# A change to a kernel

A Trainium2 kernel in raw Bass. Each change is traced through the code before it is run; then its result is given, and at the end why.

## The inputs

The reference program's inputs, by name, type and shape:

~~~text
x: float32 [8, 256, 128]
cond_8: float32 [8, 8]
L0_cond_weight: float32 [8, 128, 128]
L0_cond_mask: float32 [128, 128]
L0_cond_bias: float32 [128]
L0_ffn_gate_w: float32 [128, 8]
L0_ffn_Wg: float32 [8, 128, 352]
L0_ffn_Wu: float32 [8, 128, 352]
L0_ffn_Wd: float32 [8, 352, 128]
L0_ffn_Sg: float32 [128, 176]
L0_ffn_Su: float32 [128, 176]
L0_ffn_Sd: float32 [176, 128]
L1_cond_skill_gate: float32 [8, 128, 512]
L1_cond_skill_up: float32 [8, 128, 512]
L1_cond_skill_down: float32 [8, 512, 128]
L1_cond_shared_gate: float32 [128, 512]
L1_cond_shared_up: float32 [128, 512]
L1_cond_shared_down: float32 [512, 128]
L1_ffn_in_proj_w: float32 [384, 128]
L1_ffn_in_proj_b: float32 [384]
L1_ffn_out_proj_w: float32 [128, 128]
L1_ffn_out_proj_b: float32 [128]
L1_ffn_ln1_g: float32 [128]
L1_ffn_ln1_b: float32 [128]
L1_ffn_ln2_g: float32 [128]
L1_ffn_ln2_b: float32 [128]
L1_ffn_wg: float32 [128, 8]
L1_ffn_w1: float32 [8, 128, 512]
L1_ffn_b1: float32 [8, 512]
L1_ffn_w2: float32 [8, 512, 128]
L1_ffn_b2: float32 [8, 128]
~~~

## The kernel

This version passes the check below. Parts that the changes do not touch are left out, as marked.

~~~python
from contextlib import ExitStack
import concourse.bass as bass
from concourse import mybir
import numpy as np
ALU = mybir.AluOpType
ACT = mybir.ActivationFunctionType
AX = mybir.AxisListType
F32 = mybir.dt.float32
F32R = mybir.dt.float32r
F16 = mybir.dt.float16
BF16 = mybir.dt.bfloat16
I32 = mybir.dt.int32
U32 = mybir.dt.uint32
P = 128
B, N, D = 8, 256, 128
T = B * N
NT = T // P
E = 8
F0 = 352
FS = 176
SC = FS // 2
F1 = 512
C1 = F1 // P
C2 = 512 // P
H, HD = 4, 32
G, GN = 16, 16
CAP = T // E
SLOT_TILES = 2 * T // P + E
BIG = 3.0e38
EPS = 1e-5
SKILL_SCALE = 1.0 / 12.0
BLK = 4
NB = NT // BLK
CONST = {}
_at = 0
for _name, _width in (("ident", P), ("iota", P), ("before", P), ("row_before", P), ("row_same", P),
                      ("row_same_before", P), ("mask", P), ("token", NT), ("tile_start", SLOT_TILES),
# ... lines 38 to 40 left out
CONST_W = _at
# ... lines 42 to 45 left out
    def put(name, a):
        c[:, CONST[name][0]:CONST[name][1]] = a
# ... lines 48 to 62 left out
def block_kernel(nc, xT_d, x_d, cond_d, cw_d, cmask_d, cbias_d, vecs_d, const_d, gate_d, wgu_d, wd_d,
                 sgu_d, sd_d, wexp_d, wsh_d, w1_d, w2_d, b1_d, b2_d, wqkv_d, wo_d, bqkv_d, wg_d, cols1_d, out_d):
    with ExitStack() as ctx:
        def sb(name, shape, dt=F32):
            return ctx.enter_context(nc.sbuf_tensor(name, shape, dt))
        def sem(name):
            return ctx.enter_context(nc.semaphore(name))
        bank = [ctx.enter_context(nc.psum_tensor(f"bank{i}", [P, 512], F32)) for i in range(8)]
        h0_rows = nc.dram_tensor("h0_rows", [T, D], F32, kind="Internal").ap()
        y_rows = nc.dram_tensor("y_rows", [SLOT_TILES * P, D], F32, kind="Internal").ap()
        x1_rows = nc.dram_tensor("x1_rows", [T, D], F32, kind="Internal").ap()
# ... lines 74 to 90 left out
        wo = sb("wo", [P, D])
        bqkv = sb("bqkv", [P, 3])
        wg = sb("wg", [P, E])
        def K(name):
            return const[:, CONST[name][0]:CONST[name][1]]
# ... lines 96 to 104 left out
        t8 = sb("t8", [P, NT, E])
# ... lines 106 to 116 left out
        Q = sb("Q", [P, NT, E])
# ... lines 118 to 157 left out
        zT = xT
# ... lines 159 to 174 left out
        def batches(buffer):
            return buffer.rearrange("p (a j d) -> p a j d", a=2, j=BLK)
        att = batches(wk[0][:, 0:1024])
        attT = wk[1][:, 0:1024].rearrange("p (a n) -> p a n", a=2)
# ... lines 179 to 190 left out
        y1T = cw[:, :, :, :].rearrange("p a e d -> p (a e) d")
        lg1 = lg
        e1 = lgb
        oh1 = oh[0]
        oh1b = sb("oh1b", [P, G, E], BF16)
        rowm = {n: sb(n + "_b", [P, P], BF16) for n in ("row_before", "row_same", "row_same_before")}
        tsum = sb("tsum", [P, E])
        tsum_b = sb("tsum_b", [P, G, E], BF16)
        exb = sb("exb", [P, G, E], BF16)
        gk = sb("gk", [P, G, E])
        sm1 = sb("sm1", [P, 6, G])
        gkT = sb("gkT", [P, P])
# ... lines 203 to 207 left out
        with ExitStack() as tiles_ctx:
            wgu = tiles_ctx.enter_context(nc.sbuf_tensor("wgu", [P, E * 2 * F0], F32))
            wd = tiles_ctx.enter_context(nc.sbuf_tensor("wd", [P, E, 3, D], F32))
        with ExitStack() as gemma_ctx:
            w_hi, w_lo = ([gemma_ctx.enter_context(nc.sbuf_tensor(f"w_{part}{k}", [P, 2 * F1], F32R)) for k in range(3)]
                          for part in ("hi", "lo"))
            x1T_hi, x1T_lo = (gemma_ctx.enter_context(nc.sbuf_tensor(f"x1T_{part}", [P, 2, N], F32R))
                              for part in ("hi", "lo"))
        x1g = sb("x1g", [P, G, D])
        cblk = sb("cblk", [P, G, D])
# ... lines 218 to 258 left out
        s_AT, s_ae, s_Y, s_res, s_YT, s_yT = (
            sem(n) for n in ("att_turned", "attT_ready", "proj_product", "residual_ready",
                             "y1_turned", "y1T_ready"))
# ... lines 262 to 265 left out
        s_l1, s_gap1, s_e1, s_oh1, s_loc, s_gk, s_gkp, s_gkT, s_bp, s_base = (
            sem(n) for n in ("moe_logits", "moe_gap", "moe_exp", "moe_onehot", "moe_location",
                             "moe_gates", "gates_turned", "gatesT_ready", "bias_product",
                             "base_ready"))
        s_x1g, s_cblk, s_ym, s_fo, s_lgc, s_part, s_psum = (
            sem(n) for n in ("x1_grouped_in", "cblk_ready", "moe_product", "final_ready",
                             "moe_logits_copied", "moe_parts_ready", "moe_parts_summed"))
        s_fst = [sem(f"out_stored{i}") for i in range(2)]
        group = lambda ap, g: ap[:, P * g:P * g + P]
        block = ctx.enter_context(nc.Block())
        @block.sync
        def _(sp):
# ... lines 278 to 299 left out
            sp.dma_start(wqkv[:], wqkv_d).then_inc(s_attw, 16)
            sp.dma_start(wo[:], wo_d).then_inc(s_attw, 16)
            sp.dma_start(bqkv[:], bqkv_d).then_inc(s_attw, 16)
            sp.dma_start(wg[:], wg_d).then_inc(s_attw, 16)
# ... lines 304 to 313 left out
            def store_x1(b, par):
                sp.wait_ge(s_x1, b + 1)
                sp.dma_start(x1_rows[bass.ds(b * N, N), :].rearrange("(t p) d -> p t d", p=P),
                             x1t[:, par]).then_inc(s_x1st, 16)
            def load_gate_up(b, k):
                e = sp.value_load(cix[0:1, k, bass.ds(b, 1)], min_val=0, max_val=E - 1)
                sp.wait_ge(s_wlo[k], b)
                sp.dma_start(wk[k][:, 0:2 * F1], wexp_d[bass.ds(e, 1), :, 0:2 * F1].rearrange("a p n -> (a p) n")).then_inc(s_wk[k], 16)
            def load_down(b, k):
                e = sp.value_load(cix[0:1, k, bass.ds(b, 1)], min_val=0, max_val=E - 1)
                sp.wait_ge(s_dn, b * 6 - 6 + 2 * (k + 1))
                sp.dma_start(wk[k][:, 2 * F1:], wexp_d[bass.ds(e, 1), :, 2 * F1:].rearrange("a p n -> (a p) n")).then_inc(s_wd[k], 16)
            def row_traffic(b, par):
                load_gate_up(b, 0)
                load_gate_up(b, 1)
                load_down(b, 0)
                store_x1(b, par)
                load_down(b, 1)
# ... lines 332 to 352 left out
        def _(pool):
            nc.gpsimd.memset(hid[:], 0.0).then_inc(s_hpad, 1)
            pool.wait_ge(s_const, 16)
            nc.gpsimd.tensor_copy(before_b[:], K("before")).then_inc(s_castb, 1)
            nc.gpsimd.tensor_copy(ones_b[:], K("ones")).then_inc(s_castb, 1)
            nc.gpsimd.tensor_copy(ident_b[:], K("ident")).then_inc(s_castb, 1)
            nc.gpsimd.tensor_copy(mask_b[:], K("mask").unsqueeze(1).broadcast_to([P, H, P])).then_inc(s_castb, 1)
            for n in rowm:
                nc.gpsimd.tensor_copy(rowm[n][:], K(n)).then_inc(s_castb, 1)
            pool.wait_ge(s_sh, 48)
            def shared_xs(blk):
                pool.wait_ge(s_sde, blk + 1)
                t = xs[:, BLK * blk:BLK * blk + BLK]
                nc.gpsimd.tensor_tensor(t, sdn[:, BLK * (blk % 2):BLK * (blk % 2) + BLK], t, ALU.add).then_inc(s_xs, 1)
# ... lines 367 to 392 left out
            for b in range(B):
# ... lines 394 to 407 left out
                if b == B - 1:
                    pool.wait_ge(s_cge, 1)
                    pool.wait_ge(s_gu1, 6 * B)
                    nc.gpsimd.tensor_tensor(cblk[:], c_ge[:].unsqueeze(1).broadcast_to([P, G, D]),
                                            K("own_group").unsqueeze(2).broadcast_to([P, G, D]),
                                            ALU.mult).then_inc(s_cblk, 1)
            chain = [0]
            def link(ins):
                chain[0] += 1
                ins.then_inc(s_pool, 1)
                pool.wait_ge(s_pool, chain[0])
            def newton_steps(q):
                w, z, v = rs1[:, q % 2], newton[:, q % 2], var_e[:, q % 2]
                for _ in range(3):
                    link(nc.gpsimd.tensor_tensor(z, w, w, ALU.mult))
                    link(nc.gpsimd.tensor_tensor(z, z, v, ALU.mult))
                    link(nc.gpsimd.tensor_scalar(z, z, -0.5, 1.5, ALU.mult, ALU.add))
                    link(nc.gpsimd.tensor_tensor(w, w, z, ALU.mult))
            def rows(vec):
                return vec.unsqueeze(1).broadcast_to([P, BLK, D])
            def scale_and_shift(q):
                newton_steps(q)
                link(nc.gpsimd.tensor_tensor(shift1[:, q % 2], mv1[:, q % 2, :, 0], rs1[:, q % 2], ALU.mult))
                return nc.gpsimd.tensor_scalar(shift1[:, q % 2], shift1[:, q % 2], -1.0, None, ALU.mult)
# ... lines 432 to 436 left out
                    nc.gpsimd.tensor_tensor(x1g[:], x1g[:], n2_bc.unsqueeze(1).broadcast_to([P, G, D]), ALU.add).then_inc(s_xb, 1)
            for g in range(1, G, 2):
                pool.wait_ge(s_part, E // 2 * (g + 1))
                t = part[:, g % 4 - 1:g % 4 + 1]
                link(nc.gpsimd.tensor_tensor(t[:, :, 0:2], t[:, :, 0:2], t[:, :, 2:4], ALU.add))
                nc.gpsimd.tensor_tensor(t[:, :, 0], t[:, :, 0], t[:, :, 1], ALU.add).then_inc(s_psum, 1)
                if g % BLK == 1 and g > BLK:
                    q = g // BLK - 1
                    pool.wait_ge(s_seed2, q + 1)
                    scale_and_shift(q).then_inc(s_rs2, 1)
                if g % BLK == 3 and g > BLK:
                    q = g // BLK - 1
                    pool.wait_ge(s_nr2, BLK * (q + 1))
                    link(nc.gpsimd.tensor_tensor(nrg2[:, q % 2], nrm2[:, q % 2], rows(g2_bc), ALU.mult))
# ... lines 451 to 456 left out
        def _(act):
# ... lines 458 to 464 left out
            def shared_down_copy(blk):
                act.wait_ge(s_sdp, blk + 1)
                if blk >= 2:
                    act.wait_ge(s_xs, blk - 1)
                nc.scalar.activation(sdn[:, BLK * (blk % 2):BLK * (blk % 2) + BLK],
                                     bank[5][:].rearrange("p (t d) -> p t d", t=BLK), ACT.Copy).then_inc(s_sde, 1)
            for n in range(2 * NB):
                act.wait_ge(s_sgp, n + 1)
                if n >= 2:
                    act.wait_ge(s_sact, n - 1)
                nc.scalar.activation(sgl[:, n % 2], bank[n % 2][0:SC, :], ACT.Silu).then_inc(s_ssl, 1)
                nc.scalar.activation(sul[:, n % 2], bank[2 + n % 2][0:SC, :], ACT.Copy).then_inc(s_ssu, 1)
                if n == 3:
                    act.wait_ge(s_h0st, 16 * NB)
# ... lines 479 to 484 left out
            act.wait_ge(s_w12p, 1)
            nc.scalar.activation(W12[:, 0:512], bank[2][:], ACT.Copy).then_inc(s_w12, 1)
            def silu(j, r, ring):
                act.wait_ge(s_G, j + 1)
                if ring:
                    act.wait_ge(s_hm, j - 1)
                nc.scalar.activation(slu[:, r], bank[2 * r][:, 0:F0], ACT.Silu).then_inc(s_sl, 1)
            def hidT_copy(j, r, ring):
                act.wait_ge(s_H, j + 1)
                if ring:
                    act.wait_ge(s_D, j - 1)
                nc.scalar.activation(hidT[:, r], bank[4 + r][:, 0:3 * P], ACT.Copy).then_inc(s_he, 1)
            silu(0, 0, False)
            silu(1, 1, False)
            hidT_copy(0, 0, False)
            silu(2, 0, True)
            hidT_copy(1, 1, False)
            silu(3, 1, True)
            hidT_copy(2, 0, True)
# ... lines 504 to 508 left out
            def x1T_copy(b, par):
                act.wait_ge(s_x1p, b + 1)
                nc.scalar.activation(x1T_hi[:, par], bank[6 + par][:, 0:N], ACT.Copy).then_inc(s_x1T, 1)
            def split_hi(b, k, raw, first=False):
                act.wait_ge(s_wk[k] if k < 2 else s_wsh, 16 * b + 16)
                if not first:
                    act.wait_ge(s_gu1, b * 6 - 6 + 2 * (k + 1))
                nc.scalar.activation(w_hi[k][:], raw[:, 0:2 * F1], ACT.Copy).then_inc(s_whi[k], 1)
            def gelu(b, hh, ring):
                act.wait_ge(s_gu1, b * 6 + (hh + 1))
                if ring:
                    act.wait_ge(s_m1, b * 6 + (hh - 1))
                nc.scalar.activation(gl[:, hh % 2], bank[hh % 2][:], ACT.Gelu_apprx_tanh).then_inc(s_gl, 1)
            def z_copy(b):
                act.wait_ge(s_dn, b * 6 + 6)
                nc.scalar.activation(zT[:].rearrange("p (g l n) -> p g l n", g=G, l=B)[:, :, bass.ds(b, 1), :].rearrange("p g a n -> p g (a n)"),
                                     bank[4][:, 0:N].rearrange("p (g n) -> p g n", g=G), ACT.Copy).then_inc(s_z, 1)
            def act_row(b, par, first=False, last=False):
                for hh in range(6):
                    gelu(b, hh, not (first and hh < 2))
                    if hh == 0 and not first:
                        z_copy(b - 1)
                    if hh == 2 and not last:
                        split_hi(b + 1, 0, wk[0])
                    if hh == 4 and not last:
                        x1T_copy(b + 1, 1 - par)
                        split_hi(b + 1, 1, wk[1])
# ... lines 536 to 538 left out
            act.wait_ge(s_w12p, 2)
            nc.scalar.activation(W12[:, 512:1024], bank[3][:], ACT.Copy).then_inc(s_w12, 1)
            nc.scalar.activation(warm[:], cbias[:], ACT.Gelu_apprx_tanh)
            x1T_copy(0, 0)
            act.wait_ge(s_c2p, 1)
            nc.scalar.activation(c_ge[:], bank[5][:, 0:P], ACT.Copy).then_inc(s_cge, 1)
            act_row(0, 0, first=True)
            act_row(1, 1)
# ... lines 547 to 559 left out
                for h in range(2):
                    a = HD * h
                    nc.scalar.activation(
                        kz[a:a + HD, BLK * blk:BLK * blk + BLK, h, :],
                        bank[2 * (blk % 2) + 1][a:a + HD, :].rearrange("p (g k) -> p g k", g=BLK),
                        ACT.Identity, bias=bqkv[a:a + HD, 1:2]).then_inc(s_ka, 1)
            for i in range(G + 7):
                if i < G:
                    act.wait_ge(s_nm, i + 1)
                    if i >= 2:
                        act.wait_ge(s_PT, i - 1)
                        act.wait_ge(s_rd, i - 1)
                    for h in range(H):
# ... lines 573 to 575 left out
                if i % BLK == 2 and i >= 6 and (i - 6) // BLK < NB:
                    q = (i - 6) // BLK
                    act.wait_ge(s_AT, q + 1)
                    if q >= 2:
                        act.wait_ge(s_Y, q - 1)
                    nc.scalar.activation(attT[:, q % 2], bank[5][:], ACT.Copy).then_inc(s_ae, 1)
                if i % BLK == 0 and i >= 8:
                    q = (i - 8) // BLK
                    if q < NB - 1:
                        act.wait_ge(s_rs1, q + 1)
                    if q >= 2:
                        act.wait_ge(s_YT, q - 1)
                    for j in range(BLK if q < NB - 1 else 0):
                        nc.scalar.activation(nrm[:, q % 2, j], res[:, q % 2, j], ACT.Identity,
                                             bias=shift1[:, q % 2, j:j + 1], scale=rs1[:, q % 2, j:j + 1]).then_inc(s_nr1, 1)
                if i % BLK == 1 and i >= 9:
                    q = (i - 9) // BLK
                    act.wait_ge(s_YT, q + 1)
                    nc.scalar.activation(y1T[:, BLK * q:BLK * q + BLK], bank[7][:].rearrange("p (g k) -> p g k", g=BLK),
                                         ACT.Identity, bias=cols1[:, 1:2], scale=cols1[:, 0:1]).then_inc(s_yT, 1)
            act.wait_ge(s_gap1, 1)
            nc.scalar.activation(e1[:], t8[:], ACT.Exp).then_inc(s_e1, 1)
            act.wait_ge(s_gkp, 1)
            nc.scalar.activation(gkT[:], bank[5][:, 0:P], ACT.Copy).then_inc(s_gkT, 1)
            def normalise2(q):
                act.wait_ge(s_rs2, q + 1)
                if q >= 2:
                    act.wait_ge(s_fo, q - 1)
                for j in range(BLK):
                    nc.scalar.activation(nrm2[:, q % 2, j], macc[:, q % 2, j], ACT.Identity,
                                         bias=shift1[:, q % 2, j:j + 1], scale=rs1[:, q % 2, j:j + 1]).then_inc(s_nr2, 1)
            for blk in range(NB):
                act.wait_ge(s_bp, blk + 1)
                nc.scalar.activation(base[:, BLK * blk:BLK * blk + BLK],
                                     bank[4 + blk][:].rearrange("p (g d) -> p g d", g=BLK), ACT.Copy).then_inc(s_base, 1)
            act.wait_ge(s_gk, 1)
            for g in range(G):
                act.wait_ge(s_ym, g + 1)
                if g >= 4:
                    act.wait_ge(s_acc, g - 3)
                for e in range(E // 2):
                    nc.scalar.activation(part[:, g % 4, e], bank[2 * (g % 4) + 1][:, D * e:D * e + D], ACT.Copy,
                                         scale=gk[:, g, E // 2 + e:E // 2 + e + 1]).then_inc(s_part, 1)
                if g % BLK == 3 and g > BLK:
                    normalise2(g // BLK - 1)
        @block.tensor
        def _(pe):
            ident = K("ident")
            mm = nc.tensor.matmul
            pe.wait_ge(s_xT, 16)
            def logits(blk):
                pe.wait_ge(s_h0, blk + 1)
                for t in range(BLK * blk, BLK * blk + BLK):
                    last = mm(bank[4][:, E * t:E * t + E], h0T[:, P * t:P * t + P], gate_w[:], start=True, stop=True)
                last.then_inc(s_lgp, 1)
# ... lines 631 to 651 left out
            def prefixes():
                pe.wait_ge(s_castb, 4 + len(rowm))
                pe.wait_ge(s_taken, 1)
                mm(bank[4][:, 128:256], before_b[:], taken[:].rearrange("p t e -> p (t e)"), start=True, stop=True)
                mm(bank[4][:, 256:384], ones_b[:], taken[:].rearrange("p t e -> p (t e)"),
                   start=True, stop=True).then_inc(s_pre, 1)
            def shared_gu(n):
                blk, c = n // 2, n % 2
                if n >= 2:
                    pe.wait_ge(s_ssl, n - 1)
                    pe.wait_ge(s_ssu, n - 1)
                for i in range(2):
                    last = mm(bank[2 * i + c][0:SC, :], sgu[:, FS * i + SC * c:FS * i + SC * c + SC],
                              h0T[:, 512 * blk:512 * blk + 512], start=True, stop=True)
                last.then_inc(s_sgp, 1)
            def shared_down(blk):
                pe.wait_ge(s_sact, 2 * blk + 2)
                if blk >= 1:
                    pe.wait_ge(s_sde, blk)
                for i in range(BLK):
                    for c in range(2):
                        last = mm(bank[5][:, P * i:P * i + P], sact[:, blk % 2, c, P * i:P * i + P],
                                  sd[:, c], start=(c == 0), stop=(c == 1))
                last.then_inc(s_sdp, 1)
            def slot_table():
                pe.wait_ge(s_onehot, 1)
                for i in range(2 * NT):
                    last = mm(bank[4][:, 384:384 + SLOT_TILES], ohlo[:, i, :], ohhi[:, i], start=(i == 0), stop=(i == 2 * NT - 1))
                last.then_inc(s_tab, 1)
# ... lines 681 to 690 left out
            def turn_x(j, r4, ring):
                pe.wait_ge(s_xg[r4], (j // 4 + 1) * 16 if isinstance(j, int) else 16 * 0 + turn_x.count)
                if ring:
                    pe.wait_ge(s_xe, j)
                pe.transpose(bank[6][:, 0:P], xg[:, r4], ident).then_inc(s_X, 1)
            def expert_of(j):
                return pe.value_load(eslot[0:1, j:j + 1] if isinstance(j, int) else eslot[0:1, bass.ds(j, 1)],
                                     min_val=0, max_val=E - 1)
            def gate_up(j, r, ring, e):
                pe.wait_ge(s_xe, j + 1)
                if ring:
                    pe.wait_ge(s_hm, j - 1)
                mm(bank[2 * r][:, 0:F0], xgT[:, r], wgu[:, bass.ds(e * (2 * F0), F0)], start=True, stop=True)
                mm(bank[2 * r + 1][:, 0:F0], xgT[:, r], wgu[:, bass.ds(e * (2 * F0) + F0, F0)],
                   start=True, stop=True).then_inc(s_G, 1)
            def turn_hid(j, r, ring):
                pe.wait_ge(s_hm, j + 1)
                if ring:
                    pe.wait_ge(s_he, j - 1)
                for c in range(3):
                    last = pe.transpose(bank[4 + r][:, P * c:P * c + P], hid[:, r, P * c:P * c + P], ident)
                last.then_inc(s_H, 1)
            def down(j, r, ring, e):
                pe.wait_ge(s_he, j + 1)
                if ring:
                    pe.wait_ge(s_ye, j)
                for c in range(3):
                    last = mm(bank[7][:, 0:P], hidT[:, r, P * c:P * c + P],
                              wd[:, bass.ds(e, 1), c, :].rearrange("p a d -> p (a d)"), start=(c == 0), stop=(c == 2))
                last.then_inc(s_D, 1)
            def fold(half):
                for e in range(4 * half, 4 * half + 4):
                    for c in range(C2):
                        last = mm(bank[2 + half][:, P * (e % 4):P * (e % 4) + P], w12in[:, 0, e, c],
                                  w12in[:, 1, e, c], start=(c == 0), stop=(c == C2 - 1))
                last.then_inc(s_w12p, 1)
# ... lines 727 to 772 left out
            def turn_x1(b, par):
                pe.wait_ge(s_x1, b + 1)
                for i in range(2):
                    last = pe.transpose(bank[6 + par][:, P * i:P * i + P], x1t[:, par, i], ident)
                last.then_inc(s_x1p, 1)
            def weights(k):
                return wk[k] if k < 2 else wsh
            def gemma_gu(b, par, hh, ring):
# ... lines 781 to 787 left out
                for i in range(2):
                    for c in range(2):
                        a = F1 * i + P * (2 * q + c)
                        o = bank[2 * i + hh % 2][:, N * c:N * c + N]
                        mm(o, w_hi[k][:, a:a + P], x1T_hi[:, par], start=True, stop=False)
                        mm(o, w_hi[k][:, a:a + P], x1T_lo[:, par], start=False, stop=False)
                        last = mm(o, w_lo[k][:, a:a + P], x1T_hi[:, par], start=False, stop=True)
                last.then_inc(s_gu1, 1)
            def gemma_down(b, hh, first):
# ... lines 797 to 807 left out
                last.then_inc(s_dn, 1)
            def pe_row(b, par, first=False, last=False):
                for hh in range(6):
                    gemma_gu(b, par, hh, not (first and hh < 2))
                    if hh > 0:
                        gemma_down(b, hh - 1, first)
                    elif not first:
                        gemma_down(b - 1, 5, False)
                    if hh == 4 and not last:
                        turn_x1(b + 1, 1 - par)
# ... lines 818 to 828 left out
            pe_row(B - 1, 1, last=True)
            gemma_down(B - 1, 5, False)
            pe.wait_ge(s_attw, 80)
            pe.wait_ge(s_z, B)
            for blk in range(NB):
# ... lines 834 to 838 left out
                for i in range(2):
                    last = mm(bank[2 * (blk % 2) + i][:], wqkv[:, D * i:D * i + D], zT[:, 512 * blk:512 * blk + 512],
                              start=True, stop=True)
                last.then_inc(s_qkp, 1)
                for j in range(BLK):
                    last = mm(bank[4 + blk % 2][:, P * j:P * j + P], group(zT, BLK * blk + j), wqkv[:, 2 * D:3 * D],
                              start=True, stop=True)
                last.then_inc(s_V, 1)
            pe.wait_ge(s_qk, NB)
            pe.wait_ge(s_kk, 2 * NB)
            pe.wait_ge(s_ka, 2 * NB)
            pe.wait_ge(s_vv, NB)
            for i in range(G + 7):
                g = i
                if g < G:
                    if g >= 2:
                        pe.wait_ge(s_pr, H * (g - 1))
                    mm(bank[g % 2][:], group(qT, g), kz[:, g].rearrange("p h k -> p (h k)"), start=True, stop=False)
                    mm(bank[g % 2][:], ident_b[:], mask_b[:].rearrange("p h k -> p (h k)"),
                       start=False, stop=True).then_inc(s_S, 1)
                g = i - 1
                if 0 <= g < G:
# ... lines 861 to 863 left out
                    for h in range(H):
                        last = pe.transpose(bank[2 + g % 2][:, P * h:P * h + P], pr[:, g % 2, h], ident)
                    last.then_inc(s_PT, 1)
                g = i - 2
# ... lines 868 to 875 left out
                if i % BLK == 2 and i >= 6 and (i - 6) // BLK < NB:
                    q = (i - 6) // BLK
                    pe.wait_ge(s_att, BLK * (q + 1))
                    if q >= 1:
                        pe.wait_ge(s_ae, q)
                    for j in range(BLK):
                        last = pe.transpose(bank[5][:, P * j:P * j + P], att[:, q % 2, j], ident)
                    last.then_inc(s_AT, 1)
                if i % BLK == 3 and i >= 7:
                    q = (i - 7) // BLK
                    pe.wait_ge(s_ae, q + 1)
                    if q >= 1:
                        pe.wait_ge(s_res, q)
                    for j in range(BLK):
                        o = bank[6][:, P * j:P * j + P]
                        mm(o, group(zT, BLK * q + j), ident, start=True, stop=False)
                        last = mm(o, attT[:, q % 2, P * j:P * j + P], wo[:], start=False, stop=True)
                    last.then_inc(s_Y, 1)
                if i % BLK == 1 and i >= 9:
                    q = (i - 9) // BLK
                    if q < NB - 1:
                        pe.wait_ge(s_nr1, BLK * (q + 1))
                    else:
                        pe.wait_ge(s_nr1v, 1)
                    if q >= 1:
                        pe.wait_ge(s_lgc, q)
                    for j in range(BLK):
                        last = pe.transpose(bank[7][:, P * j:P * j + P], nrm[:, q % 2, j], ident)
                    last.then_inc(s_YT, 1)
                if i % BLK == 2 and i >= 10:
                    q = (i - 10) // BLK
                    pe.wait_ge(s_yT, q + 1)
                    for g in range(BLK * q, BLK * q + BLK):
                        last = mm(bank[7][:, E * (g % BLK):E * (g % BLK) + E], y1T[:, g], wg[:], start=True, stop=True)
                    last.then_inc(s_l1, 1)
            def moe_product(g):
                for i in range(2):
                    last = mm(bank[2 * (g % 4) + i][:], y1T[:, g], W12[:, 512 * i:512 * i + 512], start=True, stop=True)
                last.then_inc(s_ym, 1)
            moe_product(0)
            moe_product(1)
            pe.wait_ge(s_oh1, 1)
            flat = lambda t: t[:].rearrange("p g e -> p (g e)")
            mm(bank[6][:, 0:P], rowm["row_before"][:], flat(tsum_b), start=True, stop=False)
            mm(bank[6][:, 0:P], rowm["row_same"][:], flat(exb), start=False, stop=False)
            mm(bank[6][:, 0:P], rowm["row_same_before"][:], flat(oh1b), start=False, stop=True).then_inc(s_loc, 1)
            pe.wait_ge(s_gk, 1)
            pe.transpose(bank[5][:, 0:P], flat(gk), ident).then_inc(s_gkp, 1)
            pe.wait_ge(s_gkT, 1)
            pe.wait_ge(s_cblk, 1)
            for blk in range(NB):
                for j in range(BLK):
                    o = bank[4 + blk][:, P * j:P * j + P]
                    mm(o, y1T[:, BLK * blk + j], ident, start=True, stop=False)
                    last = mm(o, gkT[:], cblk[:, BLK * blk + j], start=False, stop=True)
                last.then_inc(s_bp, 1)
            for g in range(2, G):
                if g < 4:
                    pe.wait_ge(s_base, 2 * g - 2)
                if g >= 4:
                    pe.wait_ge(s_acc, g - 3)
                    pe.wait_ge(s_part, E // 2 * (g - 3))
                moe_product(g)
        @block.vector
        def _(dve):
            v = nc.vector
            chain = [0]
            def link(ins):
                chain[0] += 1
                ins.then_inc(s_dve, 1)
                dve.wait_ge(s_dve, chain[0])
            def row(ap, n):
                return ap.unsqueeze(1).broadcast_to([P, n, ap.shape[-1]])
            def col(ap, n=E):
                return ap.unsqueeze(2).broadcast_to([P, ap.shape[-1], n])
            def first_max(vals, n, top, index, onehot, tmp):
                link(v.tensor_reduce(top, vals, AX.X, ALU.max))
                link(v.tensor_tensor(tmp, vals, col(top), ALU.is_lt))
                link(v.scalar_tensor_tensor(out=tmp, in0=tmp, scalar=float(E), in1=row(K("iota")[:, 0:E], n),
                                            op0=ALU.mult, op1=ALU.add))
                link(v.tensor_reduce(index, tmp, AX.X, ALU.min))
                link(v.tensor_tensor(onehot, row(K("iota")[:, 0:E], n), col(index), ALU.is_equal))
            def moments(src, q):
                for j in range(BLK):
                    ins = v.bn_stats(st1[:, q % 2, j], src[:, q % 2, j])
                link(ins)
                for j in range(BLK):
                    ins = v.bn_aggr(mv1[:, q % 2, j], st1[:, q % 2, j])
                link(ins)
                w, u = rs1[:, q % 2], var_e[:, q % 2]
                link(v.tensor_scalar(u, mv1[:, q % 2, :, 1], EPS, None, ALU.add))
                link(v.tensor_scalar(w.bitcast(I32), u.bitcast(I32), 1, None, ALU.logical_shift_right))
                return v.tensor_scalar(w.bitcast(I32), w.bitcast(I32), -1.0, float(0x5f3759df), ALU.mult, ALU.add)
            def last_normalise(src, out, q):
                w, z, h = rs1[:, q % 2], newton[:, q % 2], half_var[:, q % 2]
                link(v.tensor_scalar(h, var_e[:, q % 2], -0.5, None, ALU.mult))
                for _ in range(3):
                    link(v.tensor_tensor(z, w, w, ALU.mult))
                    link(v.tensor_tensor(z, z, h, ALU.mult))
                    link(v.scalar_tensor_tensor(out=w, in0=z, scalar=1.5, in1=w, op0=ALU.add, op1=ALU.mult))
                for j in range(BLK):
                    ins = v.tensor_scalar(out[:, q % 2, j], src[:, q % 2, j], mv1[:, q % 2, j, 0:1],
                                          rs1[:, q % 2, j:j + 1], ALU.subtract, ALU.mult)
                return ins
# ... lines 980 to 1004 left out
            link(v.tensor_copy(lg[:], bank[4][:, 0:NT * E].rearrange("p (t e) -> p t e", t=NT)))
            first_max(lg[:], NT, mtop[0][:], itop[0][:], oh[0][:], t8[:])
            link(v.scalar_tensor_tensor(out=lgb[:], in0=oh[0][:], scalar=-BIG, in1=lg[:], op0=ALU.mult, op1=ALU.add))
            first_max(lgb[:], NT, mtop[1][:], itop[1][:], oh[1][:], t8[:])
            v.tensor_tensor(taken[:], oh[0][:], oh[1][:], ALU.add).then_inc(s_taken, 1)
            v.tensor_tensor(dlt[:], mtop[1][:], mtop[0][:], ALU.subtract).then_inc(s_dlt, 1)
# ... lines 1011 to 1045 left out
            def token_weights():
                dve.wait_ge(s_edl, 1)
                link(v.tensor_scalar(sdl[:], edl[:], 1.0, None, ALU.add))
                link(v.reciprocal(pk[:, 0], sdl[:]))
                link(v.tensor_tensor(pk[:, 1], edl[:], pk[:, 0], ALU.mult))
            def row_softmax():
                dve.wait_ge(s_ce, 1)
                link(v.tensor_reduce(cs[:, 1], ce[:], AX.X, ALU.add))
                link(v.reciprocal(cs[:, 2], cs[:, 1]))
                link(v.tensor_tensor(rw[:], ce[:], col(cs[:, 2]), ALU.mult))
            def row_first_expert():
                first_max(rw[:], B, cs[:, 3], cs[:, 4], coh[:], c8[:])
                link(v.tensor_copy(cix[:, 0], cs[:, 4]))
                link(v.scalar_tensor_tensor(out=rwb[:], in0=coh[:], scalar=-BIG, in1=rw[:], op0=ALU.mult, op1=ALU.add))
            def row_second_expert():
                first_max(rwb[:], B, cs[:, 5], cs[:, 4], coh[:], c8[:])
                link(v.tensor_copy(cix[:, 1], cs[:, 4]))
                dve.sem_inc(s_cr, 1)
            def row_weights():
                link(v.tensor_tensor(cs[:, 6], cs[:, 3], cs[:, 5], ALU.add))
                link(v.reciprocal(cs[:, 7], cs[:, 6]))
                for k, m in enumerate((3, 5)):
                    link(v.tensor_tensor(cs[:, m], cs[:, m], cs[:, 7], ALU.mult))
                    link(v.tensor_scalar(cs[:, 6], cs[:, m], SKILL_SCALE, None, ALU.mult))
                    link(v.scalar_tensor_tensor(out=cwt[:, k], in0=cs[:, m], scalar=1.0 - SKILL_SCALE, in1=cs[:, 6],
                                                op0=ALU.mult, op1=ALU.add))
            def xgT_copy(j, r, ring):
                dve.wait_ge(s_X, j + 1)
                if ring:
                    dve.wait_ge(s_G, j - 1)
                v.tensor_copy(xgT[:, r], bank[6][:, 0:P]).then_inc(s_xe, 1)
            def hidden(j, r, ring):
                dve.wait_ge(s_sl, j + 1)
                if ring:
                    dve.wait_ge(s_H, j - 1)
                v.tensor_tensor(hid[:, r, 0:F0], slu[:, r], bank[2 * r + 1][:, 0:F0], ALU.mult).then_inc(s_hm, 1)
            def y_copy(j, r4, stored):
                dve.wait_ge(s_D, j + 1)
                if stored is not None:
                    dve.wait_ge(s_yst[r4], stored)
                v.tensor_copy(ysb[:, r4], bank[7][:, 0:P]).then_inc(s_ye, 1)
# ... lines 1087 to 1128 left out
            def x1_lo(b, par):
                dve.wait_ge(s_x1T, b + 1)
                v.tensor_tensor(x1T_lo[:, par], bank[6 + par][:, 0:N], x1T_hi[:, par].bitcast(F32),
                                ALU.subtract).then_inc(s_x1lo, 1)
            def split_lo(b, k, raw):
                dve.wait_ge(s_whi[k], b + 1)
                v.tensor_tensor(w_lo[k][:], raw[:, 0:2 * F1], w_hi[k][:].bitcast(F32), ALU.subtract).then_inc(s_wlo[k], 1)
            def row_args(b, gathered, old):
                if isinstance(b, int):
                    return dict(gathered=gathered, old=old, p=lambda k, t: pk[:, k, t:t + 1], xs=lambda t: xs[:, t])
                return dict(gathered=gathered, old=old, p=lambda k, t: pk[:, k, bass.ds(t, 1)],
                            xs=lambda t: xs[:, bass.ds(t, 1), :].rearrange("p a d -> p (a d)"))
            def gemma_hid(b, hh, ring):
                k = hh // 2
                dve.wait_ge(s_gl, b * 6 + (hh + 1))
                if ring:
                    dve.wait_ge(s_dn, b * 6 + (hh - 1))
                if k < 2:
                    w = cwt[:, k, b:b + 1] if isinstance(b, int) else cwt[:, k, bass.ds(b, 1)]
                    ins = v.scalar_tensor_tensor(out=hb[:, hh % 2], in0=gl[:, hh % 2], scalar=w,
                                                 in1=bank[2 + hh % 2][:], op0=ALU.mult, op1=ALU.mult)
                else:
                    ins = v.tensor_tensor(hb[:, hh % 2], gl[:, hh % 2], bank[2 + hh % 2][:], ALU.mult)
                ins.then_inc(s_m1, 1)
            def dve_row(b, par, gathered, old, first=False, last=False):
                for hh in range(6):
                    gemma_hid(b, hh, not (first and hh < 2))
                    if hh == 2 and not last:
                        x1_row(b + 1, 1 - par, row_args(b, gathered, old))
                    if hh == 3 and not last:
                        split_lo(b + 1, 0, wk[0])
                    if hh == 4 and not last:
                        x1_lo(b + 1, 1 - par)
                    if hh == 5 and not last:
                        split_lo(b + 1, 1, wk[1])
# ... lines 1164 to 1185 left out
                        kz[a:a + HD, BLK * blk:BLK * blk + BLK, h, :],
                        bank[2 * (blk % 2) + 1][a:a + HD, :].rearrange("p (g k) -> p g k", g=BLK),
                        bqkv[a:a + HD, 1:2], None, ALU.add).then_inc(s_kk, 1)
                dve.wait_ge(s_V, blk + 1)
                v.tensor_tensor(vv[:, BLK * blk:BLK * blk + BLK], bank[4 + blk % 2][:].rearrange("p (t d) -> p t d", t=BLK),
                                row(bv_bc, BLK), ALU.add).then_inc(s_vv, 1)
            for i in range(G + 7):
                g = i
                if g < G:
                    dve.wait_ge(s_S, g + 1)
                    if g >= 2:
                        dve.wait_ge(s_pr, H * (g - 1))
                    v.tensor_reduce(nmax[:, g % 2], bank[g % 2][:].rearrange("p (h k) -> p h k", h=H), AX.X, ALU.max,
# ... lines 1199 to 1212 left out
                    dve.wait_ge(s_rd, g + 1)
                    if g >= 2 * BLK:
                        dve.wait_ge(s_AT, g // BLK - 1)
                    v.tensor_tensor(att[:, (g // BLK) % 2, g % BLK].rearrange("p (h d) -> p h d", h=H),
                                    bank[4][:, 0:P].rearrange("p (h d) -> p h d", h=H),
                                    col(rden[:, g % 2], HD), ALU.mult).then_inc(s_att, 1)
                if i % BLK == 3 and i >= 7:
                    q = (i - 7) // BLK
                    dve.wait_ge(s_Y, q + 1)
                    if q >= 2:
                        dve.wait_ge(s_nr1, BLK * (q - 1))
                    link(v.tensor_tensor(res[:, q % 2], bank[6][:].rearrange("p (g d) -> p g d", g=BLK),
                                         row(bo_bc, BLK), ALU.add))
                    dve.sem_inc(s_res, 1)
                    if q < NB - 1:
                        moments(res, q).then_inc(s_seed, 1)
                    else:
                        link(moments(res, q))
                        last_normalise(res, nrm, q).then_inc(s_nr1v, 1)
                if i % BLK == 2 and i >= 10:
                    q = (i - 10) // BLK
                    dve.wait_ge(s_l1, q + 1)
                    v.tensor_copy(lg1[:, BLK * q:BLK * q + BLK], bank[7][:, 0:BLK * E].rearrange(
                        "p (g e) -> p g e", g=BLK)).then_inc(s_lgc, 1)
            dve.wait_ge(s_lgc, NB)
            link(v.tensor_reduce(sm1[:, 0], lg1[:], AX.X, ALU.max))
            v.tensor_tensor(t8[:], lg1[:], col(sm1[:, 0]), ALU.subtract).then_inc(s_gap1, 1)
            dve.wait_ge(s_e1, 1)
            first_max(e1[:], G, sm1[:, 1], sm1[:, 2], oh1[:], Q[:])
            link(v.tensor_copy(oh1b[:], oh1[:]))
            by_e = oh1[:].rearrange("p g e -> p e g")
            link(v.tensor_copy(tot[:], by_e))
            link(v.tensor_tensor_scan(incl[:].rearrange("p e t -> p (e t)"), K("restart"),
                                      tot[:].rearrange("p e t -> p (e t)"), 0.0, ALU.mult, ALU.add))
            link(v.tensor_tensor(exb[:].rearrange("p g e -> p e g"), incl[:], tot[:], ALU.subtract))
            link(v.tensor_copy(tsum_b[:], row(incl[:, :, G - 1], G)))
            dve.sem_inc(s_oh1, 1)
            link(v.tensor_reduce(sm1[:, 3], e1[:], AX.X, ALU.add))
            link(v.reciprocal(sm1[:, 4], sm1[:, 3]))
            link(v.tensor_tensor(sm1[:, 4], sm1[:, 4], sm1[:, 1], ALU.mult))
            dve.wait_ge(s_loc, 1)
            link(v.tensor_tensor(t8[:], bank[6][:, 0:P].rearrange("p (g e) -> p g e", g=G), oh1[:], ALU.mult))
            link(v.tensor_reduce(sm1[:, 5], t8[:], AX.X, ALU.add))
            link(v.tensor_scalar(sm1[:, 5], sm1[:, 5], float(CAP), None, ALU.is_lt))
            link(v.tensor_tensor(sm1[:, 4], sm1[:, 4], sm1[:, 5], ALU.mult))
            v.tensor_tensor(gk[:], oh1[:], col(sm1[:, 4]), ALU.mult).then_inc(s_gk, 1)
            dve.wait_ge(s_gk, 1)
            for p in range(G // 2):
# ... lines 1261 to 1265 left out
                for e in range(E // 2):
                    for g in (2 * p, 2 * p + 1):
# ... lines 1268 to 1270 left out
                        ins = v.scalar_tensor_tensor(
                            out=acc, in0=bank[2 * (g % 4)][:, D * e:D * e + D], scalar=gk[:, g, e:e + 1],
                            in1=base[:, g] if e == 0 else acc, op0=ALU.mult, op1=ALU.add)
                        chain[0] += 1
# ... lines 1275 to 1296 left out
def kernel(**a):
# ... lines 1298 to 1301 left out
    def chunked(w, p=P):
        w = w.reshape(*w.shape[:-2], w.shape[-2] // p, p, w.shape[-1])
        return np.moveaxis(w, -2, 0)
# ... lines 1305 to 1307 left out
    def gemma(gate, up, down):
        d = np.moveaxis(down.reshape(-1, C1, P, D), 2, 1).reshape(-1, P, C1 * D)
        return np.concatenate([gate.reshape(-1, D, F1), up.reshape(-1, D, F1), d], axis=2)
    c = {k[3:]: v for k, v in a.items() if k.startswith("L1_")}
    ins = {
# ... lines 1313 to 1332 left out
        "wqkv": c["ffn_in_proj_w"].T,
        "wo": c["ffn_out_proj_w"].T,
        "bqkv": c["ffn_in_proj_b"].reshape(3, D).T,
        "wg": c["ffn_wg"],
        "cols1": np.stack([c["ffn_ln1_g"], c["ffn_ln1_b"]], axis=1),
    }
    nc = bacc.Bacc("TRN2", target_bir_lowering=False, num_devices=1)
    arrays, args = {}, []
    for name, v in ins.items():
        v = np.ascontiguousarray(v)
        arrays[f"in_{name}"] = v
        args.append(nc.dram_tensor(f"in_{name}", v.shape, mybir.dt.from_np(v.dtype), kind="ExternalInput").ap())
    args.append(nc.dram_tensor("out", [B, N, D], F32, kind="ExternalOutput").ap())
# ... lines 1346 to 1349 left out
~~~

## The check

Each version is built for the chip and then run in the instruction-level simulator with its race detector on. The run must end, and the outputs must be finite and agree with the reference within bounds. A version can fail by a data race, a semaphore race, a deadlock, NaN or inf, wrong values, a read of memory that it has not written, or a refusal by the build. The simulator fills memory that was never written with NaN and refuses most reads of bytes that still belong to an earlier tile.

## Change 1, to the kernel above

~~~diff
--- before.py
+++ after.py
@@ -440,8 +440,8 @@
                 t = part[:, g % 4 - 1:g % 4 + 1]
                 link(nc.gpsimd.tensor_tensor(t[:, :, 0:2], t[:, :, 0:2], t[:, :, 2:4], ALU.add))
                 nc.gpsimd.tensor_tensor(t[:, :, 0], t[:, :, 0], t[:, :, 1], ALU.add).then_inc(s_psum, 1)
-                if g % BLK == 1 and g > BLK:
-                    q = g // BLK - 1
+                if g in (BLK + 1, 2 * BLK + 1, G - 1):
+                    q = min(g // BLK - 1, NB - 2)
                     pool.wait_ge(s_seed2, q + 1)
                     scale_and_shift(q).then_inc(s_rs2, 1)
                 if g % BLK == 3 and g > BLK:
@@ -563,7 +563,7 @@
                         kz[a:a + HD, BLK * blk:BLK * blk + BLK, h, :],
                         bank[2 * (blk % 2) + 1][a:a + HD, :].rearrange("p (g k) -> p g k", g=BLK),
                         ACT.Identity, bias=bqkv[a:a + HD, 1:2]).then_inc(s_ka, 1)
-            for i in range(G + 7):
+            for i in range(G + 9):
                 if i < G:
                     act.wait_ge(s_nm, i + 1)
                     if i >= 2:
@@ -579,8 +579,8 @@
                     if q >= 2:
                         act.wait_ge(s_Y, q - 1)
                     nc.scalar.activation(attT[:, q % 2], bank[5][:], ACT.Copy).then_inc(s_ae, 1)
-                if i % BLK == 0 and i >= 8:
-                    q = (i - 8) // BLK
+                if i % BLK == 1 and i >= 9:
+                    q = (i - 9) // BLK
                     if q < NB - 1:
                         act.wait_ge(s_rs1, q + 1)
                     if q >= 2:
@@ -588,15 +588,15 @@
                     for j in range(BLK if q < NB - 1 else 0):
                         nc.scalar.activation(nrm[:, q % 2, j], res[:, q % 2, j], ACT.Identity,
                                              bias=shift1[:, q % 2, j:j + 1], scale=rs1[:, q % 2, j:j + 1]).then_inc(s_nr1, 1)
-                if i % BLK == 1 and i >= 9:
-                    q = (i - 9) // BLK
+                if i % BLK == 3 and i >= 11:
+                    q = (i - 11) // BLK
                     act.wait_ge(s_YT, q + 1)
                     nc.scalar.activation(y1T[:, BLK * q:BLK * q + BLK], bank[7][:].rearrange("p (g k) -> p g k", g=BLK),
                                          ACT.Identity, bias=cols1[:, 1:2], scale=cols1[:, 0:1]).then_inc(s_yT, 1)
             act.wait_ge(s_gap1, 1)
             nc.scalar.activation(e1[:], t8[:], ACT.Exp).then_inc(s_e1, 1)
             act.wait_ge(s_gkp, 1)
-            nc.scalar.activation(gkT[:], bank[5][:, 0:P], ACT.Copy).then_inc(s_gkT, 1)
+            nc.scalar.activation(gkT[:], bank[3][:, 0:P], ACT.Copy).then_inc(s_gkT, 1)
             def normalise2(q):
                 act.wait_ge(s_rs2, q + 1)
                 if q >= 2:
@@ -604,10 +604,11 @@
                 for j in range(BLK):
                     nc.scalar.activation(nrm2[:, q % 2, j], macc[:, q % 2, j], ACT.Identity,
                                          bias=shift1[:, q % 2, j:j + 1], scale=rs1[:, q % 2, j:j + 1]).then_inc(s_nr2, 1)
-            for blk in range(NB):
+            def base_copy(blk):
                 act.wait_ge(s_bp, blk + 1)
                 nc.scalar.activation(base[:, BLK * blk:BLK * blk + BLK],
                                      bank[4 + blk][:].rearrange("p (g d) -> p g d", g=BLK), ACT.Copy).then_inc(s_base, 1)
+            base_copy(0)
             act.wait_ge(s_gk, 1)
             for g in range(G):
                 act.wait_ge(s_ym, g + 1)
@@ -616,6 +617,11 @@
                 for e in range(E // 2):
                     nc.scalar.activation(part[:, g % 4, e], bank[2 * (g % 4) + 1][:, D * e:D * e + D], ACT.Copy,
                                          scale=gk[:, g, E // 2 + e:E // 2 + e + 1]).then_inc(s_part, 1)
+                if g == 0:
+                    base_copy(1)
+                if g == 1:
+                    base_copy(2)
+                    base_copy(3)
                 if g % BLK == 3 and g > BLK:
                     normalise2(g // BLK - 1)
         @block.tensor
@@ -848,7 +854,7 @@
             pe.wait_ge(s_kk, 2 * NB)
             pe.wait_ge(s_ka, 2 * NB)
             pe.wait_ge(s_vv, NB)
-            for i in range(G + 7):
+            for i in range(G + 9):
                 g = i
                 if g < G:
                     if g >= 2:
@@ -881,18 +887,20 @@
                     for j in range(BLK):
                         last = pe.transpose(bank[5][:, P * j:P * j + P], att[:, q % 2, j], ident)
                     last.then_inc(s_AT, 1)
-                if i % BLK == 3 and i >= 7:
+                if i % BLK == 3 and i >= 7 and (i - 7) // BLK < NB:
                     q = (i - 7) // BLK
-                    pe.wait_ge(s_ae, q + 1)
                     if q >= 1:
                         pe.wait_ge(s_res, q)
                     for j in range(BLK):
-                        o = bank[6][:, P * j:P * j + P]
-                        mm(o, group(zT, BLK * q + j), ident, start=True, stop=False)
-                        last = mm(o, attT[:, q % 2, P * j:P * j + P], wo[:], start=False, stop=True)
+                        mm(bank[6][:, P * j:P * j + P], group(zT, BLK * q + j), ident, start=True, stop=False,
+                           skip_group_check=True)
+                    pe.wait_ge(s_ae, q + 1)
+                    for j in range(BLK):
+                        last = mm(bank[6][:, P * j:P * j + P], attT[:, q % 2, P * j:P * j + P], wo[:], start=False,
+                                  stop=True, skip_group_check=True)
                     last.then_inc(s_Y, 1)
-                if i % BLK == 1 and i >= 9:
-                    q = (i - 9) // BLK
+                if i % BLK == 3 and i >= 11:
+                    q = (i - 11) // BLK
                     if q < NB - 1:
                         pe.wait_ge(s_nr1, BLK * (q + 1))
                     else:
@@ -902,8 +910,8 @@
                     for j in range(BLK):
                         last = pe.transpose(bank[7][:, P * j:P * j + P], nrm[:, q % 2, j], ident)
                     last.then_inc(s_YT, 1)
-                if i % BLK == 2 and i >= 10:
-                    q = (i - 10) // BLK
+                if i % BLK == 0 and i >= 12:
+                    q = (i - 12) // BLK
                     pe.wait_ge(s_yT, q + 1)
                     for g in range(BLK * q, BLK * q + BLK):
                         last = mm(bank[7][:, E * (g % BLK):E * (g % BLK) + E], y1T[:, g], wg[:], start=True, stop=True)
@@ -913,22 +921,25 @@
                     last = mm(bank[2 * (g % 4) + i][:], y1T[:, g], W12[:, 512 * i:512 * i + 512], start=True, stop=True)
                 last.then_inc(s_ym, 1)
             moe_product(0)
-            moe_product(1)
+            for g in range(G):
+                mm(bank[4 + g // BLK][:, P * (g % BLK):P * (g % BLK) + P], y1T[:, g], ident, start=True, stop=False,
+                   skip_group_check=True)
             pe.wait_ge(s_oh1, 1)
             flat = lambda t: t[:].rearrange("p g e -> p (g e)")
-            mm(bank[6][:, 0:P], rowm["row_before"][:], flat(tsum_b), start=True, stop=False)
-            mm(bank[6][:, 0:P], rowm["row_same"][:], flat(exb), start=False, stop=False)
-            mm(bank[6][:, 0:P], rowm["row_same_before"][:], flat(oh1b), start=False, stop=True).then_inc(s_loc, 1)
+            mm(bank[2][:, 0:P], rowm["row_before"][:], flat(tsum_b), start=True, stop=False)
+            mm(bank[2][:, 0:P], rowm["row_same"][:], flat(exb), start=False, stop=False)
+            mm(bank[2][:, 0:P], rowm["row_same_before"][:], flat(oh1b), start=False, stop=True).then_inc(s_loc, 1)
             pe.wait_ge(s_gk, 1)
-            pe.transpose(bank[5][:, 0:P], flat(gk), ident).then_inc(s_gkp, 1)
+            pe.transpose(bank[3][:, 0:P], flat(gk), ident).then_inc(s_gkp, 1)
             pe.wait_ge(s_gkT, 1)
             pe.wait_ge(s_cblk, 1)
             for blk in range(NB):
                 for j in range(BLK):
-                    o = bank[4 + blk][:, P * j:P * j + P]
-                    mm(o, y1T[:, BLK * blk + j], ident, start=True, stop=False)
-                    last = mm(o, gkT[:], cblk[:, BLK * blk + j], start=False, stop=True)
+                    last = mm(bank[4 + blk][:, P * j:P * j + P], gkT[:], cblk[:, BLK * blk + j], start=False, stop=True,
+                              skip_group_check=True)
                 last.then_inc(s_bp, 1)
+                if blk == 0:
+                    moe_product(1)
             for g in range(2, G):
                 if g < 4:
                     pe.wait_ge(s_base, 2 * g - 2)
@@ -1189,7 +1200,7 @@
                 dve.wait_ge(s_V, blk + 1)
                 v.tensor_tensor(vv[:, BLK * blk:BLK * blk + BLK], bank[4 + blk % 2][:].rearrange("p (t d) -> p t d", t=BLK),
                                 row(bv_bc, BLK), ALU.add).then_inc(s_vv, 1)
-            for i in range(G + 7):
+            for i in range(G + 9):
                 g = i
                 if g < G:
                     dve.wait_ge(s_S, g + 1)
@@ -1216,7 +1227,7 @@
                     v.tensor_tensor(att[:, (g // BLK) % 2, g % BLK].rearrange("p (h d) -> p h d", h=H),
                                     bank[4][:, 0:P].rearrange("p (h d) -> p h d", h=H),
                                     col(rden[:, g % 2], HD), ALU.mult).then_inc(s_att, 1)
-                if i % BLK == 3 and i >= 7:
+                if i % BLK == 3 and i >= 7 and (i - 7) // BLK < NB:
                     q = (i - 7) // BLK
                     dve.wait_ge(s_Y, q + 1)
                     if q >= 2:
@@ -1229,8 +1240,8 @@
                     else:
                         link(moments(res, q))
                         last_normalise(res, nrm, q).then_inc(s_nr1v, 1)
-                if i % BLK == 2 and i >= 10:
-                    q = (i - 10) // BLK
+                if i % BLK == 0 and i >= 12:
+                    q = (i - 12) // BLK
                     dve.wait_ge(s_l1, q + 1)
                     v.tensor_copy(lg1[:, BLK * q:BLK * q + BLK], bank[7][:, 0:BLK * E].rearrange(
                         "p (g e) -> p g e", g=BLK)).then_inc(s_lgc, 1)
@@ -1251,7 +1262,7 @@
             link(v.reciprocal(sm1[:, 4], sm1[:, 3]))
             link(v.tensor_tensor(sm1[:, 4], sm1[:, 4], sm1[:, 1], ALU.mult))
             dve.wait_ge(s_loc, 1)
-            link(v.tensor_tensor(t8[:], bank[6][:, 0:P].rearrange("p (g e) -> p g e", g=G), oh1[:], ALU.mult))
+            link(v.tensor_tensor(t8[:], bank[2][:, 0:P].rearrange("p (g e) -> p g e", g=G), oh1[:], ALU.mult))
             link(v.tensor_reduce(sm1[:, 5], t8[:], AX.X, ALU.add))
             link(v.tensor_scalar(sm1[:, 5], sm1[:, 5], float(CAP), None, ALU.is_lt))
             link(v.tensor_tensor(sm1[:, 4], sm1[:, 4], sm1[:, 5], ALU.mult))
~~~

### Trace

**Step 1. The hunks in order.**
- Pool final loop: the `scale_and_shift` trips become g = 5, 9, 15 with q = 0, 1, 2 (s_seed2, s_rs2).
- ScalarE attention loop: G + 9 trips. `nrm` writes move to i = 9, 13, 17, 21 and `y1T` writes to i = 11, 15, 19, 23 (bank 7, s_YT, s_yT).
- `gkT` is read from bank 3, and the base copies (banks 4 to 7) are spread over g = 0 and g = 1.
- TensorE loop: G + 9 trips. The residual product in bank 6 is split into four starts, then the s_ae wait, then four accumulations. The bank 7 transposes and logits move later.
- TensorE tail: 16 identity products into banks 4 to 7 go ahead of the s_oh1 wait. The location uses bank 2 and the gate turn bank 3. `moe_product(1)` moves behind block 0.
- VectorE: G + 9 trips, a bounded residual trip, logits copies at i = 12, 16, 20, 24, and the location read from bank 2.

**Step 2. Does the Pool delay make a cycle?** At g = 15 Pool first waits `s_part` ≥ 64 and increments s_psum. It then waits s_seed2 ≥ 3, increments s_rs2 to 3, and waits s_nr2 ≥ 12. ScalarE calls `normalise2(2)` only after its g = 15 parts, so s_part is already complete. For g = 5 and 9, q = 0 and 1 as before. The VectorE lines raising s_seed2 are left out, but no printed wait needs s_rs2 = 3 before g = 15. No cycle appears.

**Step 3. Loop trips.** With range(25), the residual runs at i = 7, 11, 15, 19 (q = 0..3), and i = 23 is excluded by `(i - 7) // BLK < NB`. Transposes run at 11, 15, 19, 23 and logits at 12, 16, 20, 24. All counts reach 4. The `attT` trip at i = 22 is excluded by its own bound.

First trip: VectorE at i = 7 yields the seed, Pool yields s_rs1 = 1, and ScalarE at i = 9 yields s_nr1 = 4. TensorE at i = 11 then turns, ScalarE at i = 11 gives s_yT = 1, and TensorE proceeds at i = 12.

Middle trip q = 2: the ScalarE write of `nrm[:, 0]` at i = 17 waits s_YT ≥ 1, from TensorE i = 11.

Last trip: VectorE writes `nrm[:, 1]` after s_Y ≥ 4, raised at TensorE i = 19. The q = 1 transposes reading that half were issued at i = 15, and the Trainium skill states that matmuls complete in program order. VectorE's s_nr1 ≥ 8 wait orders ScalarE's earlier use. That slot is safe.

**Step 4. Do the split residual groups still add?** For j = 0..3 each `mm(bank[6][:, P * j:P * j + P], ..., start=True` is issued before any accumulation. The Trainium skill's PSUM page says a first matmul clears the written bits over the whole 2 KiB bank in the quadrants it writes, leaving the data.

The j = 0 start sets bits for columns 0..127, and j = 1 clears them and sets 128..255. After j = 3 only columns 384..511 have bits set. The `start=False` matmuls at j = 0, 1, 2 therefore overwrite the residual with the attention projection, and only j = 3 adds. Three of every four groups lose `zT`. `skip_group_check=True` turns off a check; it restores no bits. This gives finite wrong values.

The same happens in the tail. `mm(bank[4 + g // BLK][:, P * (g % BLK):...], y1T[:, g], ident, start=True` opens four groups per bank, so `y1T` survives only for g % 4 = 3.

**Step 5. Which waits did the early tail products leave behind?** In the old order all writes to banks 4 to 7 came after `pe.wait_ge(s_oh1, 1)`, `s_gk`, `s_gkT` and `s_cblk`. The new 16 products precede all of these. Each bank's previous reader needs an edge:
- Bank 4: VectorE's `att` read for g = 15 raises s_att to 16, and TensorE waited `BLK * (q + 1)` = 16 at i = 18. Ordered.
- Bank 5: ScalarE's `attT` copy of q = 3 raises s_ae to 4, waited at i = 19. Ordered.
- Bank 6: VectorE's last residual read precedes s_nr1v, waited at i = 23. Ordered.
- Bank 7: TensorE writes the last logits at i = 24 and raises s_l1 to 4. VectorE then reads `bank[7][:, 0:BLK * E]` into `lg1` and raises s_lgc to 4. TensorE's last wait on s_lgc is `pe.wait_ge(s_lgc, q)` at q = 3, so only 3.

After i = 24 TensorE runs `moe_product(0)` into banks 0 and 1, which has no wait, then g = 12 writes `bank[7][:, 0:128]`. This overlaps VectorE's read of columns 0..31.

**Step 6. Is there an indirect edge for bank 7?** The wait at i = 24 is `s_yT ≥ 4`, from ScalarE, before the logits are even written. `moe_product` and the 16 products contain no wait. The first later wait is s_oh1, which does follow s_lgc = 4, but it stands after the products. Fourteen matmuls lie between the last logits matmul and the g = 12 write, yet that is elapsed time, not an ordering. The skill requires PSUM to be guarded by semaphores per bank and quadrant. The read and the write are unordered.

**Step 7. Bank 2 and bank 3 in the tail.** `moe_product(1)` writes banks 2 and 3 after s_gk (which follows VectorE's bank 2 read) and s_gkT (which follows ScalarE's bank 3 read). Those two reuses are ordered. The attention reads of these banks are partly in left-out lines.

**Step 8. Do the spread base copies block?** ScalarE's base_copy(1) needs s_bp ≥ 2, which TensorE reaches without waiting on s_base. At g = 2 TensorE needs s_base ≥ 2, given after g = 0; at g = 3 it needs 4, given after g = 1, whose s_ym = 2 comes from the moved `moe_product(1)`. No cycle arises. VectorE's waits for `base` are in left-out lines.

**Step 9. Weighing.** Two faults stand. The cleared bits corrupt the residual and the base, and would show when the outputs are compared. The bank 7 write at g = 12 has no edge from VectorE's last logits copy, which the race detector should report during the run, before any comparison. A data race is the first expected failure, with wrong values as the alternative should the detector not object to that pair.

Verdict before the run: it fails with a data race (chance of passing: 4 in 100).

### Result

The version failed with a data race.

~~~text
PsumBankConflict: PSUM bank conflict (core 0): PE WRITE(bank7) and the earlier DVE READ(bank7) both use PSUM bank 7, partitions 0-31, and nothing orders them: the earlier instruction is DVE instruction #509 and engine PE is only synchronized with DVE instructions through #508.
Prior Instruction I-5020 : DVE TensorCopy wait:S[moe_logits]>=4 out=[dt.float32@lg_set+96:[[128, 128], [1, 32]]] in=[dt.float32@bank7_set:[[512, 128], [1, 32]]]  update:S[moe_logits_copied]++1
Current Instruction I-3833 :  PE Matmult out=[dt.float32@bank7_set:[[512, 128], [1, 128]]] in=[dt.float32@const_set:[[1416, 128], [1, 128]], dt.float32@cw_set+1536:[[2048, 128], [1, 128]]] start_tensor_calc=True stop_tensor_calc=False tile_size=(128, 128) tile_position=(0, 0) 
~~~

## Trying a fix

Steps 5 and 6 found this: I-3833 is the g = 12 identity product, I-5020 (DVE #509) the last logits copy. PE is synchronized only through #508, so `s_lgc` = 4 must be awaited before bank 7. Step 4's cleared bits need one start per bank, at both places.

~~~diff
--- before.py
+++ after.py
@@ -893,5 +893,5 @@
                         pe.wait_ge(s_res, q)
                     for j in range(BLK):
-                        mm(bank[6][:, P * j:P * j + P], group(zT, BLK * q + j), ident, start=True, stop=False,
+                        mm(bank[6][:, P * j:P * j + P], group(zT, BLK * q + j), ident, start=(j == 0), stop=False,
                            skip_group_check=True)
                     pe.wait_ge(s_ae, q + 1)
@@ -923,5 +923,7 @@
             moe_product(0)
             for g in range(G):
-                mm(bank[4 + g // BLK][:, P * (g % BLK):P * (g % BLK) + P], y1T[:, g], ident, start=True, stop=False,
+                if g == BLK * (NB - 1):
+                    pe.wait_ge(s_lgc, NB)
+                mm(bank[4 + g // BLK][:, P * (g % BLK):P * (g % BLK) + P], y1T[:, g], ident, start=(g % BLK == 0), stop=False,
                    skip_group_check=True)
             pe.wait_ge(s_oh1, 1)
~~~

The wait puts the last logits copy before every bank 7 product; that copy needs only `s_l1` = 4, already issued, so no cycle forms. With one start per bank, the three later products find clear bits and overwrite, and the accumulations then add. The risk is the second cure, which relies on a start clearing the whole bank in the simulator too. Left-out readers of banks 2 and 3 and the left-out waits for `base` are a smaller risk. Chance of passing: 83 in 100.

The patched version passed the check.

The run confirms that the patched kernel passes the whole check; it was not run on a chip. The added `s_lgc` wait cures the race, and only the four bank 7 products wait for it, so the twelve before them stay free of it. It gives up the overlap of those four with the last logits copy. Neither `start` edit was tested alone, so the need for them is not proven by a run.

## Why change 1 failed

The PSUM skill page states the rule: a TensorE write and a VectorE read of one bank and quadrant together raise a hardware error and spoil the data, so a run on the chip would raise that error and could read wrong logits if the two overlap (not run). Before the change, the tail's writes to banks 4 to 7 came after the `s_oh1` wait, which VectorE raises behind its own `dve.wait_ge(s_lgc, NB)`.

The trace in hindsight. The forecast was right, and steps 5 and 6 decided it. Some details are false, and none of them bears on the verdict. Step 1 counts i = 21 among ScalarE's `nrm` writes, but at q = 3 that trip writes nothing; it also spreads all base copies over g = 0 and g = 1, but `base_copy(0)` stays ahead of the loop. Step 5 says that in the old order all writes to banks 4 to 7 came after all four waits, but the location in bank 6 came after `s_oh1` alone and the gate turn in bank 5 after `s_oh1` and `s_gk` alone. Step 4's lost bits follow from the PSUM skill page, but their wrong values were not seen, since the race ended the first run before the comparison and the patch mended both faults together. Steps 2, 7 and 8 rest partly on left-out lines, as they say for the seed, the attention reads and the waits for `base`; the patched version keeps those parts and passes the simulator.

To carry over. When matmuls are moved ahead of a wait, list for each PSUM bank and quadrant the last access by another engine and check that a wait still ahead of the first write orders it, directly or through other waits. When several groups are open at once in one bank and quadrant, a later start clears the bits of the earlier groups; one cure is a start on only the first matmul issued there, with the groups on disjoint columns.
